# A change to a kernel

A Trainium2 kernel in raw Bass. Each change is traced through the code before it is run; then its result is given, and at the end why.

## The reference

~~~python
import numpy as np
import jax
import jax.numpy as jnp
def _softmax(x, axis=-1):
    return jax.nn.softmax(x, axis=axis)
def _gelu(x):
    return jax.nn.gelu(x, approximate=True)
def _silu(x):
    return jax.nn.silu(x)
def _sigmoid(x):
    return jax.nn.sigmoid(x)
def _layernorm(x, axis=-1, eps=1e-05):
    m = jnp.mean(x, axis=axis, keepdims=True)
    v = jnp.var(x, axis=axis, keepdims=True)
    return (x - m) / jnp.sqrt(v + eps)
def _scatter_add(tgt, idx, src, axis=0):
    return tgt.at[idx].add(src)
def _segment_sum(src, seg, n):
    return jax.ops.segment_sum(src, seg, n)
kernel_name = 'mk_adaln_d1_jaxref_r8_71baa8'
def setup_inputs(seed: int=0):
    np.random.seed(seed)
    _w = jnp.asarray
    def _L0_attn_setup():
        import jax, jax.numpy as jnp
        import numpy as np
        HIDDEN = 256
        KEY = 256
        EPS = 1e-05
        key = jax.random.key(seed)
        k1, k2, k3 = jax.random.split(key, 3)
        B, S = (4, 256)
        x = jax.random.normal(k1, (B, S, HIDDEN), dtype=jnp.float32)
        bq = 1.0 / np.sqrt(HIDDEN)
        qkv = jax.random.uniform(k2, (HIDDEN, KEY * 3), minval=-bq, maxval=bq, dtype=jnp.float32)
        bo = 1.0 / np.sqrt(KEY)
        o_proj = jax.random.uniform(k3, (KEY, HIDDEN), minval=-bo, maxval=bo, dtype=jnp.float32)
        gamma = jnp.ones((HIDDEN,), dtype=jnp.float32)
        beta = jnp.zeros((HIDDEN,), dtype=jnp.float32)
        return {'x': x, 'qkv': qkv, 'o_proj': o_proj, 'gamma': gamma, 'beta': beta}
    _L0_attn_in = _L0_attn_setup()
    def _L0_ffn_setup():
        import jax, jax.numpy as jnp
        import numpy as np
        TOP_K = 4
        key = jax.random.key(seed)
        ks = jax.random.split(key, 8)
        B, S, D, E, H, HS = (2, 256, 256, 16, 128, 512)
        scaled = lambda k, shape, fan: jax.random.normal(k, shape, jnp.float32) * fan ** (-0.5)
        return {'x': jax.random.normal(ks[0], (B, S, D), jnp.float32), 'w_router': scaled(ks[1], (D, E), D), 'we1': scaled(ks[2], (E, D, H), D), 'we3': scaled(ks[3], (E, D, H), D), 'we2': scaled(ks[4], (E, H, D), H), 'ws1': scaled(ks[5], (D, HS), D), 'ws3': scaled(ks[6], (D, HS), D), 'ws2': scaled(ks[7], (HS, D), HS)}
    _L0_ffn_in = _L0_ffn_setup()
    _L0_c = _w((lambda *s: np.random.randn(*s).astype(np.float32) * 0.05)(2, 256))
    _L0_wmod = _w((lambda *s: np.random.randn(*s).astype(np.float32) * 0.05)(256, 6 * 256) * 256 ** (-0.5))
    _d = {'L0_attn_x': _L0_attn_in['x'], 'L0_attn_qkv': _L0_attn_in['qkv'], 'L0_attn_o_proj': _L0_attn_in['o_proj'], 'L0_attn_gamma': _L0_attn_in['gamma'], 'L0_attn_beta': _L0_attn_in['beta'], 'L0_ffn_w_router': _L0_ffn_in['w_router'], 'L0_ffn_we1': _L0_ffn_in['we1'], 'L0_ffn_we3': _L0_ffn_in['we3'], 'L0_ffn_we2': _L0_ffn_in['we2'], 'L0_ffn_ws1': _L0_ffn_in['ws1'], 'L0_ffn_ws3': _L0_ffn_in['ws3'], 'L0_ffn_ws2': _L0_ffn_in['ws2'], 'L0_c': _L0_c, 'L0_wmod': _L0_wmod}
    _x0 = _d['L0_attn_x']
    _d['L0_attn_x'] = jax.random.normal(jax.random.fold_in(jax.random.key(seed), 1), (2, 1024, 256), dtype=_x0.dtype)
    del _x0
    return _d
def reference(L0_attn_x, L0_attn_qkv, L0_attn_o_proj, L0_attn_gamma, L0_attn_beta, L0_ffn_w_router, L0_ffn_we1, L0_ffn_we3, L0_ffn_we2, L0_ffn_ws1, L0_ffn_ws3, L0_ffn_ws2, L0_c, L0_wmod):
    def _L0_attn_ref(x, qkv, o_proj, gamma, beta):
        import jax, jax.numpy as jnp
        import numpy as np
        HIDDEN = 256
        KEY = 256
        EPS = 1e-05
        residual = x
        mu = jnp.mean(x, axis=-1, keepdims=True)
        var = jnp.mean((x - mu) ** 2, axis=-1, keepdims=True)
        x_norm = (x - mu) / jnp.sqrt(var + EPS) * gamma + beta
        q = x_norm @ qkv[:, :KEY]
        k = x_norm @ qkv[:, KEY:2 * KEY]
        v = x_norm @ qkv[:, 2 * KEY:]
        scale = 1.0 / jnp.sqrt(jnp.float32(KEY))
        scores = jnp.einsum('bsk,btk->bst', q, k) * scale
        S_len = x.shape[1]
        causal = jnp.tril(jnp.ones((S_len, S_len), dtype=bool))
        scores = jnp.where(causal[None], scores, -jnp.inf)
        attn = jax.nn.softmax(scores, axis=-1)
        out = attn @ v
        out = out @ o_proj
        return out + residual
    def _L0_ffn_ref(x, w_router, we1, we3, we2, ws1, ws3, ws2):
        import jax, jax.numpy as jnp
        import numpy as np
        TOP_K = 4
        B, S, D = x.shape
        T = B * S
        E = w_router.shape[1]
        xt = x.reshape(T, D)
        probs = jax.nn.softmax(xt @ w_router, axis=-1)
        top_w, top_i = jax.lax.top_k(probs, TOP_K)
        top_w = top_w / jnp.sum(top_w, axis=-1, keepdims=True)
        cw = jnp.zeros((T, E), xt.dtype).at[jnp.arange(T)[:, None], top_i].add(top_w)
        g = jax.nn.silu(jnp.einsum('td,edh->teh', xt, we1)) * jnp.einsum('td,edh->teh', xt, we3)
        g = g * cw[:, :, None]
        moe_out = jnp.einsum('teh,ehd->td', g, we2)
        shared = jax.nn.silu(xt @ ws1) * (xt @ ws3) @ ws2
        k = TOP_K
        out = shared / (k + 1) + moe_out * (k / (k + 1))
        return out.reshape(B, S, D)
    x = L0_attn_x
    mod = (_silu(L0_c) @ L0_wmod).reshape(L0_c.shape[0], 6, 1, -1)
    sa, ca, ga, sb, cb, gb = (mod[:, 0], mod[:, 1], mod[:, 2], mod[:, 3], mod[:, 4], mod[:, 5])
    ga = (2 * (ga >= 0) - 1) * jnp.maximum(jnp.abs(ga), 0.25)
    gb = (2 * (gb >= 0) - 1) * jnp.maximum(jnp.abs(gb), 0.25)
    h = _layernorm(x, axis=-1) * (1 + ca) + sa
    x = x + ga * _L0_attn_ref(h, L0_attn_qkv, L0_attn_o_proj, L0_attn_gamma, L0_attn_beta)
    h = _layernorm(x, axis=-1) * (1 + cb) + sb
    x = x + gb * _L0_ffn_ref(h, L0_ffn_w_router, L0_ffn_we1, L0_ffn_we3, L0_ffn_we2, L0_ffn_ws1, L0_ffn_ws3, L0_ffn_ws2)
    return x
_drawn_inputs = setup_inputs
def setup_inputs(seed=0):
    import zlib
    import numpy as np
    out = dict(_drawn_inputs(seed))
    spreads = {'L0_attn_gamma': (1.0, 0.6), 'L0_attn_beta': (0.0, 0.8)}
    factors = {'L0_attn_qkv': 5.127,
     'L0_attn_o_proj': 5.288,
     'L0_ffn_w_router': 3.585,
     'L0_ffn_we1': 3.366,
     'L0_ffn_we3': 3.273,
     'L0_ffn_we2': 3.227,
     'L0_ffn_ws1': 7.321,
     'L0_ffn_ws3': 6.899,
     'L0_ffn_ws2': 6.845}
    for name, (base, spread) in spreads.items():
        noise = np.random.default_rng([zlib.crc32(name.encode()), seed]).standard_normal(out[name].shape)
        drawn = base * np.exp(spread * noise) if base else spread * noise
        out[name] = jnp.asarray(drawn.astype(out[name].dtype))
    for name, factor in factors.items():
        out[name] = (out[name] * factor).astype(out[name].dtype)
    return out
~~~

## The kernel

This version passes the check below. Parts that the changes do not touch are left out, as marked.

~~~python
from contextlib import ExitStack
import concourse.bass as bass
from concourse import mybir
F32 = mybir.dt.float32
F32R = mybir.dt.float32r
I32 = mybir.dt.int32
U32 = mybir.dt.uint32
ALU = mybir.AluOpType
ACT = mybir.ActivationFunctionType
AX = mybir.AxisListType
PE_ENGINE, SP_ENGINE = mybir.EngineType.PE, mybir.EngineType.SP
P = 128
D = 256
DC = D // P
B, S = 2, 1024
T = B * S
NT = S // P
TILES = B * NT
E = 16
TOPK = 4
# ... lines 21 to 24 left out
TB = 512
NB = T // TB
BT = TB // P
# ... lines 28 to 31 left out
WX = 3 * D
# ... lines 33 to 40 left out
ROW = D + 2 * E
CAP = T
XG_ROWS = E * CAP + P
NTL = (T * TOPK - E) // P + E + 1
# ... lines 45 to 51 stand in the diff
    return range(1 if n == NPAIR - 1 else 2)
def loads_of(n):
    return sum(len(tiles_of(m)) for m in range(n % RING, n + 1, RING))
def products(n):
    return sum(1 + len(tiles_of(m)) for m in range(n + 1))
HALVES = 2 * NB
ADDED_BY_POOL = HALVES - 2
# ... lines 59 to 70 left out
def units_of(t):
    row, i = divmod(t, NT)
    first = row * UNITS + (i if i < BT else BT + 2 * (i - BT))
    return [(first + n // BT, n, min(BT, i + 1 - n)) for n in range(0, i + 1, BT)]
# ... lines 75 to 79 left out
GROUPS = ((0, 3), (3, 6), (6, 9), (9, 12), (12, 16))
NG = len(GROUPS)
def group_of(t):
    return next(g for g, (first, end) in enumerate(GROUPS) if first <= t < end)
# ... lines 84 to 100 left out
UNITS_FIRST = 8
AHEAD = 8
SPLIT_FIRST = 10
def adaln_block(nc, x, qkv, o_proj, gamma, beta, w_router, we1, we3, we2, ws1, ws3, ws2, c_in, wmod, out):
    xg = nc.dram_tensor("xg_rows", (XG_ROWS, ROW), F32, kind="Internal").ap()
    yb = nc.dram_tensor("y_rows", (Y_ROWS, D), F32, kind="Internal").ap()
    ctx = ExitStack()
    with ctx:
        def sem(name):
            return ctx.enter_context(nc.semaphore(name))
        ORIGIN = (nc.sbuf_base + 31) // 32 * 32
        A, Bq, C, X1, HR = 0, 15360, 32768, 40960, 45056
        MISC = 49664
        free = [MISC]
        def at(name, where, shape, dt=F32):
            return nc.alloc_sbuf_tensor_at(name, list(shape), dt, offset=ORIGIN + 4 * where)
        def sb(name, shape, dt=F32):
            n = 1
            for m in shape[1:]:
                n *= m
            where = free[0]
            free[0] += (n + 7) // 8 * 8
            return at(name, where, shape, dt)
# ... lines 124 to 136 left out
        probs = at("probs", A + 9216, [P, 2, S])
        mod_a = at("mod_a", A + 11264, [P, B, 3 * D])
        SCR = A + 13824
# ... lines 140 to 142 left out
        rpool = at("rpool", Bq, [P, 17408], F32R)
        w_hi_r = at("w_hi_routed", Bq + 3072, [P, E, WX], F32R)
        act_g = at("act_g", Bq + 15360, [P, KEPT, TB])
# ... lines 146 to 148 left out
        h2T_hi = at("h2T_hi", C, [P, NB, DC, TB], F32R)
        h2T_lo = at("h2T_lo", C + 4096, [P, NB, DC, TB], F32R)
# ... lines 151 to 156 left out
        x1 = at("x1", X1, [P, TILES, D])
        hrow = at("hrow", HR, [P, TILES, ROW])
        hrow_i = hrow[:].bitcast(I32)
# ... lines 160 to 166 stand in the diff
        ident_r = sb("ident_r", [P, P], F32R)
        mask_r = sb("mask_r", [P, P], F32R)
        earlier = sb("earlier", [P, P])
        ones = sb("ones", [P, P])
        tb = at("tb", free[0], [P, 8, E])
        aside = at("aside", free[0] + 8 * E, [P, 2, NTL])
        dest = aside[:, 1, :].bitcast(I32)
# ... lines 174 to 188 left out
        tok4 = sb("tok4", [P, TILES])
# ... lines 190 to 192 left out
        slot_u = sb("slot_u", [P, TILES, TOPK], I32)
        carry = sb("carry", [P, E])
        lg = sb("lg", [P, 2, BT, E])
        top8 = sb("top8", [P, BT, 8])
        above = sb("above", [P, BT, E])
        chosen = sb("chosen", [P, BT, E])
        nth = sb("nth", [P, BT, E])
        picked = sb("picked", [P, BT, E])
        cw = sb("cw", [P, BT, E])
        by_expert = sb("by_expert", [P, E, BT])
        so_far = sb("so_far", [P, E, BT])
        before = sb("before", [P, E, BT])
        reset_e = sb("reset_e", [P, BT, E])
        reset_t = sb("reset_t", [P, E, BT])
# ... lines 207 to 217 stand in the diff
        KS = KEY_SLOTS * P
        V_HI, Q_HI, V_LO, Q_LO = 0, KEY_SLOTS * D, KEY_SLOTS * D + 2 * D, 2 * KEY_SLOTS * D + 2 * D
        v_hi = r_part(V_HI, KEY_SLOTS * D).rearrange("p (t d) -> p t d", d=D)
# ... lines 221 to 248 left out
        s_ld_c, s_ld_cols, s_ld_qkv, s_ld_o, s_ld_wr = (sem(n) for n in (
            "ld_c", "ld_cols", "ld_qkv", "ld_o", "ld_wr"))
        s_ld_wmod = [sem(f"ld_wmod{n}") for n in range(3)]
        s_ld_s, s_ld_w = sem("ld_w_shared"), [sem(f"ld_w{n}") for n in range(len(LOADS))]
        s_x = [sem(f"x_loaded{n}") for n in range(4)]
        s_out = sem("out_stored")
        s_const, s_ones, s_siluc, s_silub, s_gt, s_wt_mm, s_wt_a, s_wt_d = (sem(n) for n in (
            "const", "ones", "siluc", "silub", "gate_chain", "wT_mm", "wT_act", "wT_dve"))
        s_mod1_mm, s_ga_mm, s_cols_mm, s_gb_mm = (sem(n) for n in (
            "mod1_mm", "gate_a_mm", "mod_cols_mm", "gate_b_mm"))
        s_mod1, s_ga_raw, s_ga, s_cols, s_gb_raw = (sem(n) for n in (
            "mod1", "gate_a_raw", "gate_a", "mod_cols", "gate_b_raw"))
        s_gb = sem("gate_b")
        s_table, s_eps = sem("act_table"), sem("eps")
        s_constr, s_wqk_mm, s_wvo_mm, s_wvo_raw, s_wvf = (sem(n) for n in (
            "const_r", "wqk_mm", "wvo_mm", "wvo_raw", "wvo_gated"))
        s_wqk_hi, s_wqk_lo, s_wvo_hi, s_wvo_lo = (sem(n) for n in ("wqk_hi", "wqk_lo", "wvo_hi", "wvo_lo"))
        tl = {n: sem("t_" + n) for n in (
            "bn1", "stat1", "u", "h", "bn2", "stat2", "xlo", "negmax", "vqlo", "ptlo", "rinv", "x1", "bn3", "stat3",
# ... lines 268 to 271 left out
        s_veps, s_rstd = sem("variance_eps"), sem("inverse_std")
# ... lines 273 to 277 left out
        s_rt, s_shifted, s_rexp, s_lg_mm, s_rank_read = (sem(n) for n in (
            "router_chain", "shifted", "router_exp", "last_logits_mm", "rank_read"))
        s_chosen, s_rank_mm, s_slots, s_tv, s_places_mm, s_places = (sem(n) for n in (
            "chosen", "rank_mm", "slots", "tile_values", "places_mm", "places"))
        s_empty, s_regions, s_ones2 = sem("empty_row"), sem("empty_regions"), sem("router_const")
        s_sent = sem("rows_sent")
        s_whi_s, s_wlo_s, s_whi_r, s_wlo_r = (sem(n) for n in (
            "w_hi_shared", "w_lo_shared", "w_hi_routed", "w_lo_routed"))
        s_ab, s_y, s_silu, s_g, s_gated, s_shared = (sem(n) for n in (
            "gate_up_mm", "down_mm", "silu", "g", "shared_gated", "shared_added"))
        s_xs = [sem(f"xs_loaded{n}") for n in range(RING)]
        s_ends = [sem(f"ends_loaded{n}") for n in range(RING)]
# ... lines 290 to 296 stand in the diff
        out_t = out.rearrange("b (i p) d -> (b i) p d", p=P)
        def load_routed(eng, first, end, sem_):
            for c in range(DC):
                rows = slice(c * P, (c + 1) * P)
                for w, to in ((we1, w1_at(c)), (we3, w3_at(c))):
                    eng.dma_start(w_raw_r[:, first:end, to:to + H],
                                  w[first:end, rows, :].rearrange("e p h -> p e h")).then_inc(sem_, 16)
            eng.dma_start(w_raw_r[:, first:end, W2:WX], we2[first:end].rearrange("e p d -> p e d")).then_inc(sem_, 16)
# ... lines 305 to 311 stand in the diff
            with nc.allow_non_contiguous_dma(reason="small column loads"):
                sp.dma_start(cols[:, 2:2 + B, :], c_in.rearrange("b (c p) -> p b c", p=P)).then_inc(s_ld_c, 16)
            def token_tile(t):
                done(sp, "resid", t - 4)
                sp.dma_start(x_in[:, t % 4, :], x_t[t // NT, t % NT]).then_inc(s_x[t % 4], 16)
            sp.dma_start(qkv_sb[:], qkv.rearrange("(c p) n -> p c n", p=P)).then_inc(s_ld_qkv, 16)
            token_tile(0)
            with nc.allow_non_contiguous_dma(reason="small column loads"):
                sp.dma_start(cols[:, 0, :], gamma.rearrange("(c p) -> p c", p=P)).then_inc(s_ld_cols, 16)
                sp.dma_start(cols[:, 1, :], beta.rearrange("(c p) -> p c", p=P)).then_inc(s_ld_cols, 16)
            for t in range(1, 4):
                token_tile(t)
            with nc.allow_non_contiguous_dma(reason="short rows"):
                sp.dma_start(wr[:], w_router.rearrange("(c p) e -> p c e", p=P)).then_inc(s_ld_wr, 16)
            for t in range(4, 6):
                token_tile(t)
            sp.wait_ge(s_empty, 1)
            sp.dma_start(xg[0:E * CAP, :].rearrange("(e r) w -> r e w", r=CAP)[0:P],
                         empty[:].rearrange("p (e w) -> p e w", e=1).broadcast_to((P, E, ROW))
                         ).then_inc(s_regions, 16)
            sp.dma_start(xg[E * CAP:XG_ROWS, :], empty[:]).then_inc(s_regions, 16)
            for t in range(6, 9):
                token_tile(t)
            sp.wait_ge(s_cols_mm, 1)
            sp.wait_ge(s_gb_mm, B)
            sp.wait_ge(s_wvo_mm, 1)
            for c in range(DC):
                rows = slice(c * P, (c + 1) * P)
                sp.dma_start(w_raw_s[:, :, w1_at(c):w1_at(c) + H],
                             ws1[rows, :].rearrange("p (e h) -> p e h", h=H)).then_inc(s_ld_s, 16)
                sp.dma_start(w_raw_s[:, :, w3_at(c):w3_at(c) + H],
                             ws3[rows, :].rearrange("p (e h) -> p e h", h=H)).then_inc(s_ld_s, 16)
            sp.dma_start(w_raw_s[:, :, W2:WX], ws2.rearrange("(e p) d -> p e d", p=P)).then_inc(s_ld_s, 16)
# ... lines 345 to 349 left out
            sp.wait_ge(s_gb, 1)
            for n, (first, end) in enumerate(LOADS):
                if n == 2:
                    done(sp, "pT", B * UNITS - 1)
                if n == 3:
                    done(sp, "pv", TILES - 1)
                load_routed(sp, first, end, s_ld_w[n])
            sp.wait_ge(s_places, 3)
            place = [nc.alloc_register(SP_ENGINE, f"place{n}") for n in range(4)]
            for n in range(NPAIR):
                r = n % RING
                sp.load(place, places[0:1, 4 * n:4 * n + 4])
                row = [sp.snap(place[2 * i], min_val=0, max_val=XG_ROWS - P) for i in range(2)]
                col = [sp.snap(place[2 * i + 1], min_val=D, max_val=ROW - 2) for i in range(2)]
                if n == 0:
                    sp.wait_ge(s_sent, 16 * TILES * TOPK)
                if n >= RING:
                    sp.wait_ge(s_rxT, n - RING + 1)
                for i in tiles_of(n):
                    sp.dma_start(xs[:, r, i, :], xg[bass.ds(row[i], P), 0:D]).then_inc(s_xs[r], 16)
                if n >= RING:
                    sp.wait_ge(s_rg, products(n - RING))
                for i in tiles_of(n):
# ... lines 373 to 386 stand in the diff
                else:
                    sp.wait_ge(s_done, j - ADDED_BY_POOL + 1)
# ... lines 389 to 394 stand in the diff
            nc.gpsimd.memset(ident[:], 1.0).then_inc(s_const, 1)
            nc.gpsimd.memset(mask_raw[:], 0.0).then_inc(s_const, 1)
            nc.gpsimd.memset(minus_half[:], -0.5).then_inc(s_const, 1)
            pool.wait_ge(s_const, 3)
            pool.wait_ge(s_eps, 1)
            nc.gpsimd.affine_select(out=ident[:], in_=ident[:], compare_op=ALU.is_equal, fill=0.0, base=0,
                                    pattern=[[-1, P]], channel_multiplier=1).then_inc(s_const, 1)
            nc.gpsimd.affine_select(out=mask_raw[:], in_=mask_raw[:], compare_op=ALU.is_ge, fill=MASKED,
                                    base=0, pattern=[[-1, P]], channel_multiplier=1).then_inc(s_const, 1)
            nc.gpsimd.memset(empty[:], 0.0).then_inc(s_empty, 1)
            def router_constants():
                nc.gpsimd.memset(ones[:], 1.0).then_inc(s_ones2, 1)
                nc.gpsimd.memset(earlier[:], 1.0).then_inc(s_ones2, 1)
                nc.gpsimd.memset(carry[:], 0.0).then_inc(s_ones2, 1)
                nc.gpsimd.memset(reset_e[:], 1.0).then_inc(s_ones2, 1)
                nc.gpsimd.memset(reset_t[:], 1.0).then_inc(s_ones2, 1)
                nc.gpsimd.memset(by_expert[:], 0.0).then_inc(s_ones2, 1)
                pool.wait_ge(s_ones2, 6)
                nc.gpsimd.memset(reset_e[:, :, 0:1], 0.0).then_inc(s_ones2, 1)
# ... lines 414 to 429 stand in the diff
                norms, j = slice(n - 1, group[-1][0]), place_of(n, t)
                v, r = veps[:, norms, j], rstd[:, norms, j]
                for n, t in group:
                    done(pool, f"stat{n}", t)
                wide = (P, len(group))
                nc.gpsimd.tensor_tensor(v, mv[:, norms, j, 1], eps[:].broadcast_to(wide), ALU.add).then_inc(s_veps, 1)
# ... lines 436 to 438 left out
                nc.gpsimd.tensor_tensor(r, v, minus_half[:].broadcast_to(wide), ALU.pow).then_inc(s_rstd, 1)
            def mean_shift(n, t):
                j = place_of(n, t)
                inverted(pool, n, t)
                nc.gpsimd.tensor_scalar(shift[:, n - 1, t % 4:t % 4 + 1], mv[:, n - 1, j, 0:1],
                                        rstd[:, n - 1, j:j + 1], -1.0, ALU.mult, ALU.mult
                                        ).then_inc(tl[f"shift{n}"], 1)
            def residual(t):
# ... lines 447 to 449 left out
                nc.gpsimd.tensor_tensor(x1[:, t, :], h[:, t % 2, :], mod_a[:, t // NT, 2 * D:3 * D], ALU.mult
# ... lines 451 to 480 left out
            send(TILES * TOPK - sent[0])
            for n in range(NPAIR):
                r = n % RING
                pool.wait_ge(s_ry, n + 1)
                for i in tiles_of(n):
                    nc.gpsimd.indirect_dma_start(
                        out=yb, out_offset=bass.IndirectOffsetOnAxis(ap=dest[:, 2 * n + i:2 * n + i + 1].bitcast(U32), axis=0),
                        in_=y_sb[:, r, i, :], in_offset=None).then_inc(s_back[r], 16)
            pool.wait_ge(s_shared, UNITS_FIRST // SH)
# ... lines 490 to 496 stand in the diff
                act.dma_start(wmod_sb[:, :, 2 * n * D:2 * (n + 1) * D],
                              wmod[:, 2 * n * D:2 * (n + 1) * D].rearrange("(c p) n -> p c n", p=P)
                              ).then_inc(s_ld_wmod[n], 16)
# ... lines 500 to 523 left out
            nc.scalar.activation(wqk_hi, ps[:, 6, :].rearrange("p (c d) -> p c d", c=DC), ACT.Copy,
                                 scale=D ** -0.5).then_inc(s_wqk_hi, 1)
# ... lines 526 to 555 left out
            def router_exp(g):
                act.wait_ge(s_shifted, g + 1)
                mine = cw[:, 0:tiles_in(g), :]
                nc.scalar.activation(mine, mine, ACT.Exp).then_inc(s_rexp, 1)
# ... lines 560 to 566 left out
            def norm2_cols(t):
# ... lines 568 to 571 left out
                for c in range(DC):
                    last = nc.scalar.activation(h2f[:, t % 2, c, :], ps[:, Y0, c * P:(c + 1) * P], ACT.Identity,
                                                scale=mod_cols[:, t // NT, 1, c:c + 1],
# ... lines 575 to 584 left out
            for s in range(FIRST, LAST + 1):
# ... lines 586 to 615 left out
                if 0 <= t < TILES:
# ... lines 617 to 621 left out
                    for c in range(DC):
                        last = nc.scalar.activation(xf[:, t % 2, c, :], ps[:, Y0, c * P:(c + 1) * P], ACT.Identity,
                                                    scale=cols[:, 0, c:c + 1], bias=cols[:, 1, c:c + 1])
# ... lines 625 to 652 left out
                if 0 <= t < TILES:
                    done(act, "shift2", t)
                    done(act, "xT", t - 2)
                    nc.scalar.activation(xn[:, t % 2, :], h[:, t % 2, :], ACT.Identity,
                                         scale=rstd[:, 1, place_of(2, t):place_of(2, t) + 1], bias=shift[:, 1, t % 4:t % 4 + 1]
# ... lines 658 to 703 left out
            def y_rows(n):
                r = n % RING
                act.wait_ge(s_rdown, n + 1)
                if n >= RING:
                    act.wait_ge(s_back[r], 16 * loads_of(n - RING))
# ... lines 709 to 727 left out
        def _(dve):
# ... lines 729 to 731 left out
            for b in range(B):
                for c in range(DC):
                    nc.vector.tensor_scalar(silu_b[:, b, c, :], silu_b[:, b, c, :], silu_c[:, b, c:c + 1], None,
                                            ALU.mult).then_inc(s_silub, 1)
# ... lines 736 to 744 left out
            def gate(dst, src, tmp):
                def then(ins):
                    gates[0] += 1
                    ins.then_inc(s_gt, 1)
# ... lines 749 to 820 left out
            def link(ins):
                chain[0] += 1
                ins.then_inc(s_rt, 1)
            def settle():
                dve.wait_ge(s_rt, chain[0])
# ... lines 826 to 835 left out
            def route_choose(g):
                n = tiles_in(g)
                full = (P, n, E)
                mine = lg[:, g % 2, 0:n]
# ... lines 840 to 846 stand in the diff
                nc.vector.tensor_tensor(cw[:, 0:n], mine, top8[:, 0:n, 0:1].broadcast_to(full), ALU.subtract
                                        ).then_inc(s_shifted, 1)
                fourth = top8[:, 0:n, TOPK - 1:TOPK].broadcast_to(full)
                link(nc.vector.tensor_tensor(over_, mine, fourth, ALU.is_gt))
                link(nc.vector.tensor_tensor(equal, mine, fourth, ALU.is_equal))
                settle()
                link(nc.vector.tensor_reduce(need[:, 0:n], over_, AX.X, ALU.add))
                link(nc.vector.tensor_tensor_scan(flat(nth)[:, 0:n * E], flat(reset_e)[:, 0:n * E],
                                                  flat(chosen)[:, 0:n * E], 0.0, ALU.mult, ALU.add))
                settle()
                link(nc.vector.tensor_scalar(need[:, 0:n], need[:, 0:n], -1.0, float(TOPK), ALU.mult, ALU.add))
                settle()
                link(nc.vector.tensor_tensor(place, place, need[:, 0:n].broadcast_to(full), ALU.is_le))
                settle()
                link(nc.vector.tensor_tensor(equal, equal, place, ALU.mult))
                settle()
                link(nc.vector.tensor_tensor(equal, equal, over_, ALU.add))
                settle()
            def route_count(g):
                n = tiles_in(g)
                by_e = chosen[:, 0:n].rearrange("p t e -> p e t")
                settle()
# ... lines 869 to 875 left out
                link(nc.vector.tensor_tensor_scan(flat(so_far), flat(reset_t), flat(by_expert), 0.0, ALU.mult,
                                                  ALU.add))
                settle()
                link(nc.vector.tensor_copy(carry[:], so_far[:, :, BT - 1]))
                nc.vector.tensor_tensor(before[:, :, 0:n], so_far[:, :, 0:n], by_e, ALU.subtract
                                        ).then_inc(s_chosen, 1)
                if g == NG - 1:
                    settle()
            def rank_read(g):
# ... lines 885 to 890 left out
                nc.vector.tensor_tensor(above[:, 0:n], src.rearrange("p (t e) -> p t e", e=E),
                                        region[:].rearrange("p (t e) -> p t e", t=1).broadcast_to((P, n, E)), ALU.add
                                        ).then_inc(s_rank_read, 1)
            def route_slots(g):
                n = tiles_in(g)
                full = (P, n, E)
                tiles = slice(*GROUPS[g])
# ... lines 898 to 906 stand in the diff
                link(nc.vector.tensor_reduce(sum_, mine, AX.X, ALU.add))
                dve.wait_ge(s_rank_read, g + 1)
                for k in range(TOPK):
                    link(nc.vector.scalar_tensor_tensor(out=matched[:, k, 0:n * E], in0=flat(picked)[:, 0:n * E],
                                                        scalar=float(k + 1), in1=flat(above)[:, 0:n * E],
                                                        op0=ALU.is_equal, op1=ALU.mult))
                settle()
                link(nc.vector.reciprocal(sum_, sum_))
                settle()
                link(nc.vector.scalar_tensor_tensor(out=end_of(hrow, 1), in0=mine, scalar=TOPK / (TOPK + 1.0),
                                                    in1=sum_.broadcast_to(full), op0=ALU.mult, op1=ALU.mult))
                settle()
                with nc.allow_low_precision(reason="whole numbers, one of each sum is not nought"):
                    nc.vector.tensor_reduce(slot_u[:, tiles, :].rearrange("p t k -> p k t"),
                                            matched[:, :, 0:n * E].rearrange("p k (t e) -> p k t e", e=E), AX.X,
                                            ALU.add).then_inc(s_slots, 1)
            def route_places():
                count, tiles_of, upto, from_, past, own, a1, a2 = (tb[:, n, :] for n in range(8))
# ... lines 925 to 927 left out
                settle()
# ... lines 929 to 938 left out
                link(nc.vector.tensor_tensor(from_, upto, tiles_of, ALU.subtract))
                link(nc.vector.tensor_scalar(past, upto, lane[:], None, ALU.is_le))
                settle()
                link(nc.vector.scalar_tensor_tensor(out=own, in0=from_, scalar=lane[:], in1=past, op0=ALU.is_le,
                                                    op1=ALU.subtract))
                link(nc.vector.tensor_reduce(tv[:, 0:1], past, AX.X, ALU.add))
                settle()
                link(nc.vector.tensor_tensor(a1, own, from_, ALU.mult))
                link(nc.vector.tensor_tensor(a2, own, count, ALU.mult))
                settle()
                link(nc.vector.tensor_reduce(tv[:, 1:2], a1, AX.X, ALU.add))
                link(nc.vector.tensor_reduce(tv[:, 2:3], a2, AX.X, ALU.add))
                settle()
                link(nc.vector.tensor_scalar(tv[:, 3:4], lane[:], tv[:, 1:2], float(P), ALU.subtract, ALU.mult))
                link(nc.vector.tensor_scalar(tv[:, 4:5], tv[:, 2:3], float(P), None, ALU.subtract))
                link(nc.vector.tensor_scalar(tv[:, 6:7], tv[:, 0:1], float(E - 1), None, ALU.min))
                settle()
                link(nc.vector.tensor_tensor(tv[:, 4:5], tv[:, 3:4], tv[:, 4:5], ALU.min))
                link(nc.vector.tensor_scalar(tv[:, 7:8], tv[:, 6:7], 2.0, float(D), ALU.mult, ALU.add))
                settle()
                link(nc.vector.tensor_scalar(tv[:, 4:5], tv[:, 4:5], 0.0, None, ALU.max))
                settle()
# ... lines 961 to 966 stand in the diff
                dve.wait_ge(s_places_mm, 1)
                by_tile = places[0:1, 0:2 * NTL].rearrange("p (n two) -> p n two", two=2)
                nc.vector.tensor_copy(by_tile[:, :, 0], column(0, 0, 1)).then_inc(s_places, 1)
                nc.vector.tensor_copy(by_tile[:, :, 1], column(1, 0, 1)).then_inc(s_places, 1)
                nc.vector.tensor_copy(places[0:1, 2 * NTL:3 * NTL], column(2, 0, 1)).then_inc(s_places, 1)
                link(nc.vector.tensor_scalar(aside[:, 0, :], column(3), lane[:], None, ALU.is_gt))
                link(nc.vector.tensor_scalar(aside[:, 1, :], column(4), lane[:], None, ALU.is_le))
                settle()
                link(nc.vector.tensor_tensor(aside[:, 0, :], aside[:, 0, :], aside[:, 1, :], ALU.max))
                settle()
                link(nc.vector.tensor_tensor(aside[:, 0, :], aside[:, 0, :], spare[:], ALU.mult))
                settle()
# ... lines 979 to 986 left out
            def g_step(n):
                bank, whole = unit(n)
                dve.wait_ge(s_silu, n + 1)
                nc.vector.scalar_tensor_tensor(out=whole, in0=whole, scalar=1.0 / (TOPK + 1), in1=ps[:, bank + 1, :],
                                               op0=ALU.mult, op1=ALU.mult).then_inc(s_g, 1)
            def shared_out(b):
                dve.wait_ge(s_y, SH * (b + 1))
                out_ps = ps[:, 4:6, :].rearrange("p k (t d) -> p (k t) d", d=D)
                gate_ = gate_b[:, b * TB // S:b * TB // S + 1, :].broadcast_to((P, BT, D))
                if b == 0:
                    dve.wait_ge(s_gb, 1)
                nc.vector.tensor_tensor(out_ps, out_ps, gate_, ALU.mult).then_inc(s_gated, 1)
                dve.wait_ge(s_gated, b + 1)
                mine = x1[:, b * BT:(b + 1) * BT, :]
                done(dve, "z2", b * BT + BT - 1)
                nc.vector.tensor_tensor(mine, mine, out_ps, ALU.add).then_inc(s_shared, 1)
            sums = [0]
            def then(ins):
                sums[0] += 1
                ins.then_inc(s_sum, 1)
            def summed():
# ... lines 1008 to 1041 stand in the diff
                if s == -3:
                    wqk_split()
                    gate_a(0)
                    wvo_gate(0)
# ... lines 1046 to 1057 left out
                if 0 <= t < TILES:
                    done(dve, "scores", t)
                    done(dve, "exp", t - 4)
                    nc.vector.tensor_reduce(negmax[:, t % 4:t % 4 + 1], score_banks(t), AX.X, ALU.max,
# ... lines 1062 to 1074 left out
                if 0 <= c < TILES:
# ... lines 1076 to 1080 left out
                    nc.vector.scalar_tensor_tensor(out=h[:, c % 2, :], in0=x_in[:, c % 4, :],
                                                   scalar=mv[:, 0, c % 4, 0:1], in1=mod_a[:, c // NT, D:2 * D],
                                                   op0=ALU.subtract, op1=ALU.mult).then_inc(tl["u"], 1)
# ... lines 1084 to 1087 left out
                if 0 <= c < TILES:
                    inverted(dve, 1, c)
                    done(dve, "u", c)
                    nc.vector.scalar_tensor_tensor(out=h[:, c % 2, :], in0=h[:, c % 2, :],
                                                   scalar=rstd[:, 0, c % 4:c % 4 + 1], in1=mod_a[:, c // NT, 0:D],
                                                   op0=ALU.mult, op1=ALU.add).then_inc(tl["h"], 1)
# ... lines 1094 to 1105 left out
                if 0 <= t < TILES:
# ... lines 1107 to 1113 left out
                    nc.vector.scalar_tensor_tensor(out=x1[:, t, :], in0=pv_out(t),
                                                   scalar=rinv[:, t % 4:t % 4 + 1], in1=x1[:, t, :],
                                                   op0=ALU.mult, op1=ALU.add).then_inc(tl["x1"], 1)
# ... lines 1117 to 1155 left out
            for n in range(SH, AHEAD):
                g_step(n)
                if n > SH and n % SH == 1:
                    shared_out(n // SH - 1)
                if n == 5:
# ... lines 1161 to 1166 stand in the diff
                dve.wait_ge(s_rxhi, n + 1)
                nc.vector.tensor_tensor(xT_lo[:, n % 2].rearrange("p i c t -> p (i c t)"), ps[:, 6 + n % 2, :],
                                        xT_hi[:, n % 2].rearrange("p i c t -> p (i c t)").bitcast(F32), ALU.subtract
                                        ).then_inc(s_rxlo, 1)
# ... lines 1171 to 1175 left out
            def g_rows(n):
                dve.wait_ge(s_rsilu, n + 1)
                dve.wait_ge(s_ends[n % RING], 16 * loads_of(n))
                if n >= 2:
                    dve.wait_ge(s_rgT, n - 2 + 1)
                of = slice(2 * n, 2 * n + len(tiles_of(n)))
                nc.vector.tensor_tensor(dest[:, of], ends[:, n % RING, 0:len(tiles_of(n)), 0].bitcast(I32),
                                        aside[:, 0, of], ALU.max).then_inc(s_rg, 1)
                for i in tiles_of(n):
                    nc.vector.scalar_tensor_tensor(out=r_g[:, n % 2, i, :], in0=r_silu[:, n % 2, i, :],
                                                   scalar=ends[:, n % RING, i, 1:2],
                                                   in1=ps[:, n % 2, i * D + H:(i + 1) * D], op0=ALU.mult,
                                                   op1=ALU.mult).then_inc(s_rg, 1)
            x_lo_rows(0)
            shared_out(UNITS_FIRST // SH - 1)
            for n in range(NPAIR + 1):
                if n < NPAIR:
# ... lines 1193 to 1195 left out
                if n + 2 < NPAIR:
                    x_lo_rows(n + 2)
                if 0 <= n - 1:
# ... lines 1199 to 1226 stand in the diff
        def _(pe):
            def split3(dst, w, x_, first, last):
                nc.tensor.matmul(dst, w[0], x_[0], start=first, stop=False)
# ... lines 1230 to 1295 left out
            def logits(t, to):
                done(pe, "h2f", t)
                if t == 0:
                    pe.wait_ge(s_ld_wr, 16)
                for c in range(DC):
                    last = nc.tensor.matmul(to, h2f[:, t % 2, c, :], wr[:, c, :], start=(c == 0), stop=(c == DC - 1))
# ... lines 1302 to 1308 stand in the diff
                                        before[:, :, 0:n].rearrange("p e t -> p t e"), start=False, stop=True)
            def tile_places():
                pe.wait_ge(s_chosen, NG)
                nc.tensor.matmul(ps[:, Y1, COUNT_AT:COUNT_AT + E], ones[:], carry[:], start=True, stop=True)
            def tile_values():
                pe.wait_ge(s_tv, 1)
                for n, what in enumerate((5, 7, 6, 8, 2)):
                    last = nc.tensor.matmul(ps[:, Y0, n * NTL:(n + 1) * NTL], tv[:, what:what + 1].broadcast_to((P, P)),
                                            ident[:, 0:NTL], start=True, stop=True)
# ... lines 1318 to 1337 left out
            def down(n):
# ... lines 1339 to 1342 left out
                if n == UNITS_FIRST:
                    pe.wait_ge(s_ry, NPAIR)
                if e == 0 and b == NB - 1:
                    pe.wait_ge(s_g, max(m for m in range(UNITS_SH) if unit(m)[0] == LAST_ROWS) + 1)
# ... lines 1347 to 1495 left out
            def rows_back(n):
                pe.wait_ge(s_xs[n % RING], 16 * loads_of(n))
                if n >= 2:
                    pe.wait_ge(s_rxlo, n - 2 + 1)
                else:
                    pe.wait_ge(s_places, 3)
# ... lines 1502 to 1533 left out
            def rows_down(n, of):
# ... lines 1535 to 1537 left out
                else:
                    pe.wait_ge(s_shared, UNITS_FIRST // SH)
# ... lines 1540 to 1543 left out
            pe.wait_ge(s_places, 3)
# ... lines 1545 to 1593 left out
~~~

## The check

Each version is built for the chip and then run in the instruction-level simulator with its race detector on. The run must end, and the outputs must be finite and agree with the reference within bounds. A version can fail by a data race, a semaphore race, a deadlock, NaN or inf, wrong values, a read of memory that it has not written, or a refusal by the build. The simulator fills memory that was never written with NaN and refuses most reads of bytes that still belong to an earlier tile. The race detector takes semaphore waits and drains, with what follows from them, as order. Queue order serves between TensorE's matmuls and transposes, except in the row-tile case below; on another engine it does not order a compute instruction's write after an earlier compute instruction's read, whatever the distance. It also counts as data races, when nothing orders them, two engines on one PSUM bank and 32-partition quadrant, reads included; two matmuls from different row tiles of one tiling mode into one bank and quadrant; and two Pool instructions in which different Q7 cores both read or both write the same 16 partitions, the cores being counted from each operand's start partition. A wait on an engine's compute instruction covers its earlier compute instructions. Most reads of SBUF or PSUM bytes last written under another tensor's name are refused, padding included.

## Change 1, to the kernel above

~~~diff
--- before.py
+++ after.py
@@ -45,7 +45,7 @@
 NPAIR = NTL // 2
 UNITS_SH = NB * SH
 RING = 4
-Y_ROWS = 1 + T * TOPK + 2 * RING * P
+Y_ROWS = T * (1 + TOPK) + 2 * RING * P
 LOADS = ((0, 4), (7, 12), (4, 7), (12, 16))
 LOAD_OF = {e: n for n, (first, end) in enumerate(LOADS) for e in range(first, end)}
 def tiles_of(n):
@@ -160,7 +160,9 @@
         empty = at("empty", HR + (TILES - 1) * ROW, [P, ROW])
         xs = at("xs", HR, [P, RING, 2, D])
         y_sb = at("y_sb", HR + RING * 2 * D, [P, RING, 2, D])
-        y_in = [at(f"y_in{b}", A + 6144 + b * BT * TOPK * D, [P, BT, TOPK, D]) for b in range(NB)]
+        y_in = [at(f"y_in{b}", (A + 6144, Bq + 3072)[b // 2] + b % 2 * BT * TOPK * D, [P, TOPK, BT, D])
+                for b in range(NB)]
+        assert 2 * BT * TOPK * D <= (E - TOPK + 1) * WX
         mod_cols = sb("mod_cols", [P, B, 2, DC])
         gate_b = sb("gate_b", [P, B, D])
         ident = sb("ident", [P, P])
@@ -207,11 +209,15 @@
         need = sb("need", [P, BT, 1])
         total = sb("total", [P, BT, 1])
         over = at("over", free[0], [P, E, E])
+        reached = at("reached", free[0], [P, TOPK, NPAIR])
+        passed = at("passed", free[0] + TOPK * NPAIR, [P, TOPK, RING])
         matched = sb("matched", [P, TOPK, BT * E])
         tv = sb("tv", [P, 10])
         spare = sb("spare", [P, NTL])
         places = sb("places", [1, 2 * NTL + NTL], I32)
         ends = sb("ends", [P, RING, 2, 2])
+        pair_first = sb("pair_first", [P, RING * NPAIR // RING])
+        marks = sb("marks", [1, TOPK * RING], I32)
         assert ORIGIN + 4 * free[0] <= nc.sbuf_usable_end, (ORIGIN + 4 * free[0], nc.sbuf_usable_end)
         def r_part(at_, n):
             return rpool[:, at_:at_ + n]
@@ -290,7 +296,7 @@
         s_back = [sem(f"y_sent{n}") for n in range(RING)]
         s_rxT, s_rxhi, s_rxlo, s_rgu, s_rsilu, s_rg, s_rgT, s_rghi, s_rglo, s_rdown, s_ry = (sem("r_" + n) for n in (
             "xT", "xhi", "xlo", "gate_up", "silu", "g", "gT", "ghi", "glo", "down", "y"))
-        s_yin = [sem(f"y_in{n}") for n in range(2 * NB)]
+        s_yin = [sem(f"y_in{n}") for n in range(NB)]
         s_sum, s_added, s_done = sem("sums"), sem("shared_summed"), sem("tiles_done")
         s_scaled, s_done_p = sem("rows_scaled"), sem("tiles_done_by_pool")
         x_t = x.rearrange("b (i p) d -> b i p d", p=P)
@@ -305,7 +311,7 @@
         def part(j):
             b, half = divmod(j, 2)
             rows = slice(half * BT // 2, (half + 1) * BT // 2)
-            return y_in[b][:, rows], x1[:, j * BT // 2:(j + 1) * BT // 2, :]
+            return y_in[b][:, :, rows], x1[:, j * BT // 2:(j + 1) * BT // 2, :]
         block = ctx.enter_context(nc.Block())
         @block.sync
         def _(sp):
@@ -373,14 +379,15 @@
                     with nc.allow_non_contiguous_dma(reason="a row's destination and weight"):
                         sp.dma_start(ends[:, r, i, :], xg[bass.ds(row[i], P), bass.ds(col[i], 2)]
                                      ).then_inc(s_ends[r], 16)
-            for r in range(RING):
-                sp.wait_ge(s_back[r], 16 * loads_of(NPAIR - RING + r))
-            for b in range(NB):
-                for half in range(2):
-                    first = 1 + (b * BT + half * BT // 2) * P * TOPK
-                    rows = slice(half * BT // 2, (half + 1) * BT // 2)
-                    sp.dma_start(y_in[b][:, rows], yb[first:first + BT // 2 * P * TOPK, :].rearrange(
-                        "(t p k) d -> p t k d", p=P, k=TOPK)).then_inc(s_yin[2 * b + half], 16)
+            sp.wait_ge(s_places, 4)
+            mark = [sp.value_load(marks[0:1, n:n + 1], min_val=32, max_val=2 * 16 * NPAIR // RING)
+                    for n in range(TOPK * RING)]
+            for k in range(TOPK):
+                for r in range(RING):
+                    sp.wait_ge(s_back[r], mark[RING * k + r])
+                rows = yb[(1 + k) * T:(2 + k) * T, :].rearrange("(p t) d -> p t d", t=TILES)
+                for b in range(NB):
+                    sp.dma_start(y_in[b][:, k], rows[:, b * BT:(b + 1) * BT, :]).then_inc(s_yin[b], 16)
             for j in range(HALVES):
                 if j < ADDED_BY_POOL:
                     sp.wait_ge(s_done_p, j + 1)
@@ -389,6 +396,8 @@
                 for t in range(j * BT // 2, (j + 1) * BT // 2):
                     sp.dma_start(out_t[t], x1[:, t, :]).then_inc(s_out, 16)
             sp.wait_ge(s_out, 16 * TILES)
+            for r in range(RING):
+                sp.wait_ge(s_back[r], 16 * loads_of(NPAIR - RING + r))
         @block.gpsimd
         def _(pool):
             nc.gpsimd.memset(eps[:], EPS).then_inc(s_eps, 1)
@@ -414,16 +423,18 @@
                 nc.gpsimd.memset(reset_t[:, :, 0:1], 0.0).then_inc(s_ones2, 1)
                 nc.gpsimd.affine_select(out=earlier[:], in_=earlier[:], compare_op=ALU.is_ge, fill=0.0, base=-1,
                                         pattern=[[1, P]], channel_multiplier=-1).then_inc(s_ones2, 1)
-                nc.gpsimd.iota(tok4[:], pattern=[[P * TOPK, TILES]], base=0, channel_multiplier=TOPK,
+                nc.gpsimd.iota(tok4[:], pattern=[[1, TILES]], base=0, channel_multiplier=TILES,
                                allow_small_or_imprecise_dtypes=True).then_inc(s_ones2, 1)
                 nc.gpsimd.iota(region[:], pattern=[[CAP, E]], base=0, channel_multiplier=0,
                                allow_small_or_imprecise_dtypes=True).then_inc(s_ones2, 1)
                 nc.gpsimd.iota(steps[:], pattern=[[P, E]], base=0, channel_multiplier=0,
                                allow_small_or_imprecise_dtypes=True).then_inc(s_ones2, 1)
-                nc.gpsimd.iota(spare[:], pattern=[[0, NTL // (2 * RING)], [P, 2 * RING]], base=1 + T * TOPK,
+                nc.gpsimd.iota(spare[:], pattern=[[0, NTL // (2 * RING)], [P, 2 * RING]], base=T * (1 + TOPK),
                                channel_multiplier=1, allow_small_or_imprecise_dtypes=True).then_inc(s_ones2, 1)
                 nc.gpsimd.iota(lane[:], pattern=[[0, 1]], base=0, channel_multiplier=1,
                                allow_small_or_imprecise_dtypes=True).then_inc(s_ones2, 1)
+                nc.gpsimd.iota(pair_first[:], pattern=[[2, RING], [2 * RING, NPAIR // RING]], base=0,
+                               channel_multiplier=0, allow_small_or_imprecise_dtypes=True).then_inc(s_ones2, 1)
             READ_BY = {1: "h", 2: "xn", 3: "z2"}
             def inverse_std(group):
                 (n, t), count = group[0], POWERS[group[0]]
@@ -490,7 +501,7 @@
             for j in range(ADDED_BY_POOL):
                 y, mine = part(j)
                 pool.wait_ge(s_scaled, j + 1)
-                nc.gpsimd.tensor_tensor(mine, mine, y[:, :, 0, :], ALU.add).then_inc(s_done_p, 1)
+                nc.gpsimd.tensor_tensor(mine, mine, y[:, 0], ALU.add).then_inc(s_done_p, 1)
         @block.scalar
         def _(act):
             def load_modulation(n):
@@ -840,7 +851,7 @@
                 over_, equal, place = above[:, 0:n], chosen[:, 0:n], nth[:, 0:n]
                 done(dve, "lg", GROUPS[g][1] - 1)
                 if g == 0:
-                    dve.wait_ge(s_ones2, 14)
+                    dve.wait_ge(s_ones2, 15)
                 for t in range(n):
                     link(nc.vector.max(top8[:, t, :], mine[:, t, :]))
                 settle()
@@ -898,9 +909,10 @@
                 mine, sum_ = cw[:, 0:n], total[:, 0:n]
                 def end_of(m, i):
                     return m[:, tiles, D:ROW].rearrange("p t (e two) -> p t e two", two=2)[:, :, :, i]
-                link(nc.vector.tensor_tensor(end_of(hrow_i, 0), nth[:, 0:n],
-                                             tok4[:, tiles].rearrange("p (t e) -> p t e", e=1).broadcast_to(full),
-                                             ALU.add))
+                link(nc.vector.scalar_tensor_tensor(
+                    out=end_of(hrow_i, 0), in0=nth[:, 0:n], scalar=float(T),
+                    in1=tok4[:, tiles].rearrange("p (t e) -> p t e", e=1).broadcast_to(full),
+                    op0=ALU.mult, op1=ALU.add))
                 dve.wait_ge(s_rexp, g + 1)
                 link(nc.vector.tensor_tensor(mine, mine, chosen[:, 0:n], ALU.mult))
                 settle()
@@ -961,6 +973,21 @@
                 link(nc.vector.scalar_tensor_tensor(out=tv[:, 5:6], in0=tv[:, 0:1], scalar=float(CAP), in1=tv[:, 4:5],
                                                     op0=ALU.mult, op1=ALU.add))
                 nc.vector.tensor_tensor(tv[:, 8:9], tv[:, 3:4], tv[:, 4:5], ALU.subtract).then_inc(s_tv, 1)
+            def route_marks():
+                upto = tb[0:1, 2, E - TOPK:E]
+                link(nc.vector.tensor_tensor(
+                    reached[0:1], pair_first[0:1].rearrange("p (k n) -> p k n", k=1).broadcast_to((1, TOPK, NPAIR)),
+                    upto.rearrange("p (k n) -> p k n", n=1).broadcast_to((1, TOPK, NPAIR)), ALU.is_lt))
+                settle()
+                link(nc.vector.tensor_reduce(passed[0:1].rearrange("p k r -> p (k r)"),
+                                             reached[0:1].rearrange("p k (r m) -> p (k r) m", r=RING), AX.X, ALU.add))
+                settle()
+                link(nc.vector.tensor_scalar(passed[0:1], passed[0:1], 32.0, None, ALU.mult))
+                settle()
+                link(nc.vector.tensor_scalar(passed[0:1, :, RING - 1], passed[0:1, :, RING - 1],
+                                             float(16 * loads_of(NPAIR - 1)), None, ALU.min))
+                settle()
+                nc.vector.tensor_copy(marks[:], passed[0:1].rearrange("p k r -> p (k r)")).then_inc(s_places, 1)
             def route_tables():
                 def column(n, first=0, end=P):
                     return ps[first:end, Y0, n * NTL:(n + 1) * NTL]
@@ -1008,34 +1035,33 @@
                 dve.wait_ge(s_sum, sums[0])
             def add_shared(j):
                 y, _ = part(j)
-                dve.wait_ge(s_yin[j], 16)
+                dve.wait_ge(s_yin[j // 2], 16 * TOPK)
                 dve.wait_ge(s_y, SH * (j // 2 + 1))
                 summed()
-                nc.vector.tensor_tensor(y[:, :, 0, :], y[:, :, 0, :],
+                nc.vector.tensor_tensor(y[:, 0], y[:, 0],
                                         ps[:, (LAST_ROWS if j // 2 == NB - 1 else 4) + j % 2, :].rearrange(
                                             "p (t d) -> p t d", d=D), ALU.add
                                         ).then_inc(s_added, 1)
-            def add_halves(j):
+            def add_rows(j):
                 y, _ = part(j)
-                dve.wait_ge(s_yin[j], 16)
+                dve.wait_ge(s_yin[j // 2], 16 * TOPK)
+                then(nc.vector.tensor_tensor(y[:, 0:2], y[:, 0:2], y[:, 2:4], ALU.add))
+                summed()
+                then(nc.vector.tensor_tensor(y[:, 0], y[:, 0], y[:, 1], ALU.add))
+            def scale(j):
+                y, _ = part(j)
                 if j >= HALVES // 2:
                     dve.wait_ge(s_added, j - HALVES // 2 + 1)
-                then(nc.vector.tensor_tensor(y[:, :, 0:2, :], y[:, :, 0:2, :], y[:, :, 2:4, :], ALU.add))
-            def add_rest(j):
-                y, _ = part(j)
-                summed()
-                then(nc.vector.tensor_tensor(y[:, :, 0, :], y[:, :, 0, :], y[:, :, 1, :], ALU.add))
-            def scale(j):
-                y, _ = part(j)
-                summed()
+                else:
+                    summed()
                 b = j // 2
-                nc.vector.tensor_tensor(y[:, :, 0, :], y[:, :, 0, :],
+                nc.vector.tensor_tensor(y[:, 0], y[:, 0],
                                         gate_b[:, b * TB // S:b * TB // S + 1, :].broadcast_to((P, BT // 2, D)),
                                         ALU.mult).then_inc(s_scaled, 1)
             def finish(j):
                 y, mine = part(j)
                 dve.wait_ge(s_scaled, j + 1)
-                nc.vector.tensor_tensor(mine, mine, y[:, :, 0, :], ALU.add).then_inc(s_done, 1)
+                nc.vector.tensor_tensor(mine, mine, y[:, 0], ALU.add).then_inc(s_done, 1)
             for s in range(FIRST, LAST + 1):
                 if s == -4:
                     modulation1(0)
@@ -1161,6 +1187,7 @@
                     route_places()
                 if n == 6:
                     route_tables()
+                    route_marks()
                 for e in splits.get(n, []):
                     split_routed(e)
             def x_lo_rows(n):
@@ -1199,28 +1226,18 @@
                     g_rows_lo(n - 1)
                 if SPLIT_FIRST + n < E:
                     split_routed(SPLIT_FIRST + n)
-            for n in range(UNITS_FIRST, UNITS_SH):
-                k = n - UNITS_FIRST
+            for j, n in enumerate(range(UNITS_FIRST, UNITS_SH)):
                 g_step(n)
-                if k > 2:
-                    add_halves(k - 2)
-                if k == 2:
-                    add_halves(0)
-                if k == 5:
-                    add_shared(4)
-                    add_shared(5)
-                if k >= 2:
-                    add_rest(k - 2)
-                    scale(k - 2)
-            for j in range(HALVES - 2, HALVES):
-                y, _ = part(j)
-                dve.wait_ge(s_yin[j], 16)
-                then(nc.vector.tensor_tensor(y[:, :, 0:2, :], y[:, :, 0:2, :], y[:, :, 2:4, :], ALU.add))
-                add_rest(j)
+                add_rows(j)
+                if j < HALVES // 2:
+                    scale(j)
+                if j == HALVES - 2:
+                    for m in range(HALVES // 2, HALVES - 2):
+                        add_shared(m)
+                        scale(m)
             for j in range(HALVES - 2, HALVES):
                 add_shared(j)
             for j in range(HALVES - 2, HALVES):
-                dve.wait_ge(s_added, j - HALVES // 2 + 1)
                 scale(j)
                 finish(j)
         @block.tensor
@@ -1302,7 +1319,7 @@
                 return last
             def rank(g, to):
                 pe.wait_ge(s_chosen, g + 1)
-                pe.wait_ge(s_ones2, 14)
+                pe.wait_ge(s_ones2, 15)
                 n = tiles_in(g)
                 nc.tensor.matmul(to, earlier[:], chosen[:, 0:n].rearrange("p t e -> p (t e)"), start=True, stop=False)
                 return nc.tensor.matmul(to.rearrange("p (t e) -> p t e", e=E), ones[:],
~~~

### Trace

1. The hunks in order.
   - `Y_ROWS` becomes `T * (1 + TOPK) + 2 * RING * P`.
   - `y_in` becomes `[P, TOPK, BT, D]`; blocks 0 and 1 sit at A+6144, blocks 2 and 3 at Bq+3072.
   - New names are `reached`, `passed` (at `free[0]`), `pair_first` and `marks`.
   - `s_yin` shrinks to NB semaphores, and `part` slices the third axis.
   - SP replaces full `s_back` waits by 16 loaded marks, and moves the full waits to its end.
   - Pool changes `tok4` and `spare`, adds the `pair_first` iota and adds `y[:, 0]`.
   - `s_ones2` waits go from 14 to 15.
   - The destination becomes nth*T + tok.
   - `route_marks` is added and called after `route_tables`.
   - The DVE tail is reordered into `add_rows`, `add_shared`, `scale` and `finish`.

2. Constants. T=2048, TILES=16, BT=4, NB=4. NTL = 8176//128 + 17 = 63 + 17 = 80, so NPAIR=40 and the last pair has one tile. HALVES=8 and ADDED_BY_POOL=6. `loads_of(39)` = 9*2+1 = 19.

3. Do the row numbers agree? `tok4` is 16p+t. The old rows started at 1 with `tok4` based at 0, so nth runs 1 to 4 for chosen experts. The destination is 2048*nth + 16p + t, giving rows 2048 to 10239. SP reads `yb[(1+k)*T:(2+k)*T]` as `(p t)` with t=16, and k=0 meets nth=1. Token (p=127, t=15) is offset 2047, the last row. Spare rows start at 10240, eight tiles of 128, ending at 11264, which equals `Y_ROWS`. All values are whole and below 2^24, so fp32 is exact. The output keeps partition p, tile t, matching `out_t[t]`. The mapping is consistent.

4. Can k be read before its last writer? Chosen experts are numbered by an ascending scan, so the k-th (from 0) of four lies at expert 12+k or lower. `tb[0:1, 2, E-TOPK:E]` is `upto` for experts 12 to 15. It is inclusive, since `from_ = upto - tiles_of` and `past` is `upto <= lane`. Thus tiles numbered below upto[12+k] hold every such row. A pair straddling the boundary has first tile 2n < upto and is counted.

5. The mark arithmetic. The iota pattern `[[2, 4], [8, 10]]` gives, for r=0, 0, 8, ..., 72, and for r=3, 6, 14, ..., 78. Counting those below upto gives the pairs of ring slot r; times 32 gives two DMAs each. For r=3 with all ten pairs, 320 is cut to 304 = 16*19. A middle case upto=20 counts 0, 8, 16 in slot 0 (96) and 6, 14 in slot 3 (64). For k=0 all 2048 first-choice rows lie in experts 0 to 12, so upto is at least 16 and every slot has at least two pairs: `min_val=32` holds, and `max_val` is 320.

6. Can a mark be met by increments of a later pair while an earlier DMA is in flight? The Trainium skill's DMA page warns that two DMAs in flight on one semaphore can satisfy an intermediate threshold. Here `y_rows(n)` has `act.wait_ge(s_back[r], 16 * loads_of(n - RING))`, and Pool sends pair n only after `s_ry` reaches n+1. Pair n+4 cannot post until pair n reached its full count, and every mark is a whole-pair level. This closes the threshold. Concurrent later scatters write other rows: higher nth regions or spare ones.

7. What do the new addresses overwrite? y_in holds 4096 words per block, so blocks 2 and 3 cover Bq+3072 to Bq+11264: routed high weights of experts 0 to 10, since 8192/768 = 10.67. The first DMA follows every tile of experts 0 to 12 through its sent rows, hence their matmuls. Later tiles use experts 13 to 15, starting 9984 words in; tiles past the total are clamped to 15. The new assertion checks 8192 <= 9984. Earlier splits on DVE or ACT precede later row work on those queues, which feeds the waited scatter.

8. A+6144 to A+14336 was already blocks 0 and 1, but is now loaded while experts 13 to 15 may run. The low weights' address is in left-out lines. If they start at A+6144, the same assertion covers them; a start several thousand words lower would collide. The printed lines show no collision there.

9. `reached` takes 160 words and `passed` 16, inside the 256 words of `matched` and `over`. Each is written under its own name before being read. The chained `settle()` calls in `route_places` and `route_tables` cover the older readers. `tb` sits at an earlier `free[0]`; `aside` begins 128 words later, so `route_tables` does not touch `tb` by its printed writes. The tensors that share its bytes are left out.

10. `route_marks` shapes: `[1, 4, 40]` compared, reduced as `(k r) m` to 16 values, scaled, cut and copied to int32. Each dependence has a `settle()`. The fourth `s_places` increment follows the three table copies on DVE, and SP waits for 4 before loading. Other waits at 3 still hold.

11. `s_ones2` counts six memsets, two column resets, one select and five iotas: 14. The new iota makes 15, awaited by DVE before any routing work and by PE. New allocations are 56 words, 224 bytes per partition; the whole total cannot be formed, and the assertion stands in the file. SP holds 16 loaded marks beside four place registers; the register budget is not printed and the Trainium skill does not give it.

12. The DVE tail. `s_yin[b]` gets four DMAs, 64, and DVE waits for 16*TOPK=64, the full count. j=0: `g_step(8)`, sum halves, `summed`, sum rows, then `scale(0)` after `summed`. j=3 likewise. j=4 and 5 only sum. j=6 sums, then `add_shared(4)` waits `s_y` 12, which needs units up to 11, all already given by `g_step`; `scale(4)` waits `s_added` 1, and 5 follows with 2. j=7 sums; then shared 6 and 7 take `s_added` to 4, with `s_y` 16 after `g_step(15)`. `s_scaled` rises in order 1 to 8. No cycle appears: unit 15 is not needed by the wait for 12.

13. Are values kept? Halves 0 to 3 got the shared part through `shared_out`; halves 4 to 7 add it before the gate. Pool adds 0 to 5 after `s_scaled`, and DVE finishes 6 and 7, matching SP's store waits. `y[:, 0]` is `[P, 2, 256]`, the shape of `mine`, the gate and half a PSUM bank pair. No Pool operand is in PSUM. The sums touch only SBUF apart from the single PSUM input of `add_shared`.

14. Weighing. No certain fault is found. The riskiest new access is the early load of `y_in` over routed weights and from `yb` in mid-flight; the per-slot mark waits and `y_rows`' own `s_back` wait order it. What remains is the unprinted placement of the low weights, the bytes beneath `tb`, and the register and space budgets. The forecast is a pass.

Verdict before the run: it passes the check (chance of passing: 80 in 100).

### Result

The version passed the check. It also gave the right result on a Trainium2 chip.

## Why change 1 passed

A near version produced NaN or inf:

~~~text
NonfiniteError: hrow_79 has 377 nan elements, 1.0226779513888888%
~~~

From that version to this one:

~~~diff
--- before.py
+++ after.py
@@ -46,5 +46,5 @@
 UNITS_SH = NB * SH
 RING = 4
-Y_ROWS = 1 + T * TOPK + 2 * RING * P
+Y_ROWS = T * (1 + TOPK) + 2 * RING * P
 LOADS = ((0, 4), (7, 12), (4, 7), (12, 16))
 LOAD_OF = {e: n for n, (first, end) in enumerate(LOADS) for e in range(first, end)}
@@ -381,10 +381,10 @@
                                      ).then_inc(s_ends[r], 16)
             sp.wait_ge(s_places, 4)
-            mark = [nc.alloc_register(SP_ENGINE, f"mark{n}") for n in range(TOPK * RING)]
-            sp.load(mark, marks[0:1, :])
+            mark = [sp.value_load(marks[0:1, n:n + 1], min_val=32, max_val=2 * 16 * NPAIR // RING)
+                    for n in range(TOPK * RING)]
             for k in range(TOPK):
                 for r in range(RING):
-                    sp.wait_ge(s_back[r], sp.snap(mark[RING * k + r], min_val=32, max_val=16 * 2 * NPAIR // RING))
-                rows = yb[1 + k * T:1 + (k + 1) * T, :].rearrange("(p t) d -> p t d", t=TILES)
+                    sp.wait_ge(s_back[r], mark[RING * k + r])
+                rows = yb[(1 + k) * T:(2 + k) * T, :].rearrange("(p t) d -> p t d", t=TILES)
                 for b in range(NB):
                     sp.dma_start(y_in[b][:, k], rows[:, b * BT:(b + 1) * BT, :]).then_inc(s_yin[b], 16)
@@ -424,5 +424,5 @@
                 nc.gpsimd.affine_select(out=earlier[:], in_=earlier[:], compare_op=ALU.is_ge, fill=0.0, base=-1,
                                         pattern=[[1, P]], channel_multiplier=-1).then_inc(s_ones2, 1)
-                nc.gpsimd.iota(tok4[:], pattern=[[1, TILES]], base=1 - T, channel_multiplier=TILES,
+                nc.gpsimd.iota(tok4[:], pattern=[[1, TILES]], base=0, channel_multiplier=TILES,
                                allow_small_or_imprecise_dtypes=True).then_inc(s_ones2, 1)
                 nc.gpsimd.iota(region[:], pattern=[[CAP, E]], base=0, channel_multiplier=0,
@@ -430,5 +430,5 @@
                 nc.gpsimd.iota(steps[:], pattern=[[P, E]], base=0, channel_multiplier=0,
                                allow_small_or_imprecise_dtypes=True).then_inc(s_ones2, 1)
-                nc.gpsimd.iota(spare[:], pattern=[[0, NTL // (2 * RING)], [P, 2 * RING]], base=1 + T * TOPK,
+                nc.gpsimd.iota(spare[:], pattern=[[0, NTL // (2 * RING)], [P, 2 * RING]], base=T * (1 + TOPK),
                                channel_multiplier=1, allow_small_or_imprecise_dtypes=True).then_inc(s_ones2, 1)
                 nc.gpsimd.iota(lane[:], pattern=[[0, 1]], base=0, channel_multiplier=1,
~~~

The easiest place to break is the integer destination kept in `hrow`, an F32 tensor written through `hrow_i = hrow[:].bitcast(I32)`. Every expert's slot gets a destination, not only the four chosen, and experts before the first chosen one very likely have `nth` 0 (its final write is left out).

With `base=0` in the `tok4` iota, such a slot holds 16p+t, from 0 to 2047, whose bits read as zero or a tiny float. With `base=1 - T` it held -2047 to 0. A negative int32 that small, such as -2047 = 0xFFFFF801, has all exponent bits set and a nonzero fraction, so as fp32 it is NaN.

The message fits: 377 elements at 1.02268% means 36864 in all, which is 128*288, one token tile of `ROW` = D + 2*E words. 377/128 is about 2.9 such slots per token.

The other hunks move reading, spare rows and size along: region 0 of `yb` stays unread, `(1 + k) * T` starts the slices, `T * (1 + TOPK)` the spare rows. The change from `sp.load` to `sp.value_load` is not tied to the message.

The deciding rule, that NaN on the way is refused, comes from the check and the message; the bit pattern follows from the code. The version passed on a chip; no chip result of the near version is shown.

The trace in hindsight. The forecast was right. Step 3 decided it: it recounted rows 2048 to 10239 and the spare rows up to 11264 correctly. It traced only `nth` 1 to 4, though; slots with `nth` 0, whose sign is what the near version broke on, were never examined, so the real risk closed without being seen. The step 14 choice, the early `y_in` load, is a sound concern but not where the near version failed. Steps 7, 8 and 9 leaned on left-out lines (splits, low weights, the bytes under `tb`), and step 11 on an unprinted register budget. The simulator and chip passes settle that the build accepted space and registers and that these places did no visible harm on the runs.

To carry over. When an index formula is rebased and its integers sit in a float tensor that gets checked, evaluate it also for entries never used: a small negative int32 reads as NaN in fp32.
